# A change to a kernel

A Trainium2 kernel in raw Bass. Each change is traced through the code before it is run; then its result is given, and at the end why.

## The reference

~~~python
import numpy as np
import jax
import jax.numpy as jnp
def _softmax(x, axis=-1):
    return jax.nn.softmax(x, axis=axis)
def _gelu(x):
    return jax.nn.gelu(x, approximate=True)
def _silu(x):
    return jax.nn.silu(x)
def _sigmoid(x):
    return jax.nn.sigmoid(x)
def _layernorm(x, axis=-1, eps=1e-05):
    m = jnp.mean(x, axis=axis, keepdims=True)
    v = jnp.var(x, axis=axis, keepdims=True)
    return (x - m) / jnp.sqrt(v + eps)
def _scatter_add(tgt, idx, src, axis=0):
    return tgt.at[idx].add(src)
def _segment_sum(src, seg, n):
    return jax.ops.segment_sum(src, seg, n)
kernel_name = 'mk_adaln_ffn_d1_seqx_r2_3c370b'
def setup_inputs(seed: int=0):
    np.random.seed(seed)
    _w = jnp.asarray
    def _rec_inputs():
        import jax
        import jax.numpy as jnp
        _rk = jax.random.key(seed)
        x = -0.0003929 + 0.9999 * jax.random.normal(jax.random.fold_in(_rk, 1), (128, 128, 512), jnp.float32)
        _lenS = 128 - jax.random.randint(jax.random.fold_in(_rk, 7), (128,), 0, max(1, 128 // 4) + 1, jnp.int32)
        _lenS2 = 128 - jax.random.randint(jax.random.fold_in(_rk, 8), (128,), 0, max(1, 128 // 4) + 1, jnp.int32)
        itok_B_0_63 = jax.random.randint(jax.random.fold_in(_rk, 11), (128,), 0, 64, jnp.int32)
        return (x, itok_B_0_63)
    x, itok_B_0_63 = _rec_inputs()
    def _L0_cond_setup():
        import jax, jax.numpy as jnp
        import numpy as np
        NUM_CATEGORIES = 64
        INPUT_DIM = 512
        HIDDEN_DIM = 512
        B = 128
        S = 64
        key = jax.random.key(seed)
        kx, kc, kw = jax.random.split(key, 3)
        x = jax.random.normal(kx, (B, S, INPUT_DIM), dtype=jnp.float32)
        cat_ids = jax.random.randint(kc, (B,), 0, NUM_CATEGORIES, dtype=jnp.int32)
        W = 0.02 * jax.random.normal(kw, (NUM_CATEGORIES, INPUT_DIM, HIDDEN_DIM), dtype=jnp.float32)
        b = jnp.zeros((NUM_CATEGORIES, HIDDEN_DIM), dtype=jnp.float32)
        return {'x': x, 'cat_ids': cat_ids, 'W': W, 'b': b}
    _L0_cond_all = _L0_cond_setup()
    _L0_cond_in = {k: v for k, v in _L0_cond_all.items() if k in ('W', 'b')}
    del _L0_cond_all
    def _L0_ffn_setup():
        import jax, jax.numpy as jnp
        import numpy as np
        EPS = 1e-08
        key = jax.random.key(seed)
        kx, kw = jax.random.split(key)
        x = jax.random.normal(kx, (8, 2048, 512), dtype=jnp.float32)
        weight = jax.random.normal(kw, (512, 512), dtype=jnp.float32) * (1.0 / np.sqrt(512))
        return {'x': x, 'weight': weight}
    _L0_ffn_all = _L0_ffn_setup()
    _L0_ffn_in = {k: v for k, v in _L0_ffn_all.items() if k in ('weight',)}
    del _L0_ffn_all
    return {'x': x, 'itok_B_0_63': itok_B_0_63, 'L0_cond_W': _L0_cond_in['W'], 'L0_cond_b': _L0_cond_in['b'], 'L0_ffn_weight': _L0_ffn_in['weight']}
def reference(x, itok_B_0_63, L0_cond_W, L0_cond_b, L0_ffn_weight):
    import jax
    import jax.numpy as jnp
    def _L0_cond_ref(x, cat_ids, W, b):
        import jax, jax.numpy as jnp
        import numpy as np
        NUM_CATEGORIES = 64
        INPUT_DIM = 512
        HIDDEN_DIM = 512
        B = 128
        S = 64
        selected_W = W[cat_ids]
        selected_b = b[cat_ids]
        out = jnp.einsum('bsd,bdh->bsh', x, selected_W) + selected_b[:, None, :]
        return out
    def _L0_ffn_ref(x, weight):
        import jax, jax.numpy as jnp
        import numpy as np
        EPS = 1e-08
        w_scale = jnp.mean(jnp.abs(weight)) + EPS
        u = weight / w_scale
        w_quant = u + jax.lax.stop_gradient(jnp.clip(jnp.round(u), -1.0, 1.0) - u)
        a_scale = jnp.max(jnp.abs(x), axis=-1, keepdims=True) + EPS
        z = jnp.clip(x / a_scale * 127.0, -128.0, 127.0)
        a_quant = z + jax.lax.stop_gradient(jnp.round(z) - z)
        y = jnp.einsum('bsi,oi->bso', a_quant, w_quant)
        y = y * (w_scale * a_scale / 127.0)
        return y
    x = x + _L0_ffn_ref(_L0_cond_ref(x, itok_B_0_63, L0_cond_W, L0_cond_b), L0_ffn_weight)
    return x
_drawn_inputs = setup_inputs
def setup_inputs(seed=0):
    import zlib
    import numpy as np
    out = dict(_drawn_inputs(seed))
    spreads = {'L0_cond_b': (0.0, 0.1)}
    factors = {}
    for name, (base, spread) in spreads.items():
        noise = np.random.default_rng([zlib.crc32(name.encode()), seed]).standard_normal(out[name].shape)
        drawn = base * np.exp(spread * noise) if base else spread * noise
        out[name] = jnp.asarray(drawn.astype(out[name].dtype))
    for name, factor in factors.items():
        out[name] = (out[name] * factor).astype(out[name].dtype)
    return out
~~~

## The kernel

This version passes the check below. Parts that the changes do not touch are left out, as marked.

~~~python
import concourse.bass as bass
from concourse import mybir
from contextlib import ExitStack
F32 = mybir.dt.float32
F32R = mybir.dt.float32r
BF16 = mybir.dt.bfloat16
I32 = mybir.dt.int32
I8 = mybir.dt.int8
ALU = mybir.AluOpType
ACT = mybir.ActivationFunctionType
AX = mybir.AxisListType
P = 128
EPS = 1e-8
LEVELS = 127.0
NEW, W_OFFSET, RAW_OFFSET, CATEGORY, XT_ELEMENT, ROWS_ELEMENT, COLUMNS = 0, 1, 2, 3, 4, 5, 8
SEED_OFFSET, HI_NEW, HI_OFFSET, HI_RAW, HI_OUT, HI_COLUMNS = 0, 1, 2, 3, 4, 8
CAT_COLUMNS = 4
def adaln_ffn(nc, x, x_t, itok, cond_wb, ffn_t, out):
    B, S, D = x.shape
    C, _, W_ROW = cond_wb.shape
    O, KD = D, D // P
    KH = ffn_t.shape[1] // O
    H, W_FREE = KH * P, KD * KH * P
    assert B == P and S == P and W_ROW == W_FREE + H
    U = 8
    W_RING, XT_RING, Q_RING, STAT_RING = 4, 4, 4, 4
    COND_BANKS, PS_RING = 4, 2
    LO_AHEAD, HI_AHEAD, W_AHEAD, XT_AHEAD, ROWS_AHEAD = 3, 4, 6, 5, 1
    X_AHEAD, SEED_AHEAD, T_BEHIND, Y_BEHIND, STORE_BEHIND = 2, 3, 2, 3, 4
    PIECES = 2
    PIECE = W_FREE // PIECES
    BUSY, BUSY_BEHIND = 20, 4
    ctx = ExitStack()
    with ctx:
        def sb(name, shape, dt=F32):
            return ctx.enter_context(nc.sbuf_tensor("sb_" + name, shape, dt))
        def sem(name):
            return ctx.enter_context(nc.semaphore(name))
        w_raw = sb("w_raw", [P, W_RING * W_ROW])
        w_hi = sb("w_hi", [P, W_RING * W_FREE], F32R)
        w_lo = sb("w_lo", [P, W_RING * W_FREE], F32R)
        x_rows = sb("x_rows", [P, U, D])
        xT_raw = sb("xT_raw", [P, XT_RING, D])
        xT_hi = sb("xT_hi", [P, XT_RING, D], F32R)
        xT_lo = sb("xT_lo", [P, XT_RING, D], F32R)
        a_rounded = sb("a_rounded", [P, Q_RING, H], I8)
        aT = sb("aT", [P, Q_RING, H], BF16)
        absmax = sb("absmax", [P, STAT_RING])
        a_step = sb("a_step", [P, STAT_RING])
        a_inv = sb("a_inv", [P, STAT_RING])
        y_scale = sb("y_scale", [P, STAT_RING])
        ident = sb("ident", [P, P])
        ones = sb("ones", [P, P])
        zeros = sb("zeros", [P, H], BF16)
        free_index = sb("free_index", [P, P])
        part_index = sb("part_index", [P, 1])
        cat_row_i = sb("cat_row_i", [P, B], I32)
        cat_col_i = sb("cat_col_i", [P, 1], I32)
        cat_row = sb("cat_row", [P, B])
# ... lines 60 to 77 left out
        cat_col_bf = sb("cat_col_bf", [P, 1], BF16)
        part_index_bf = sb("part_index_bf", [P, 1], BF16)
        n_cats_below = sb("n_cats_below", [P, 1], I32)
        slots = sb("slots", [P, 1], I32)
        w_offset_col = sb("w_offset_col", [P, 1], BF16)
        raw_offset_col = sb("raw_offset_col", [P, 1], BF16)
        table = sb("table", [1, B + W_AHEAD, COLUMNS], I32)
        act_table = sb("act_table", [1, B + HI_AHEAD + STORE_BEHIND, HI_COLUMNS], I32)
        ffn_raw = sb("ffn_raw", [P, KH * O])
        ffn_abs = sb("ffn_abs", [P, KH * O], BF16)
        ffn_sum = sb("ffn_sum", [P, 1])
        w_scale = sb("w_scale", [P, 1])
        w_step = sb("w_step", [P, 1])
        half_up = sb("half_up", [P, 1])
        half_down = sb("half_down", [P, 1])
        ffn_minus = sb("ffn_minus", [P, KH * O], BF16)
        ffnT = sb("ffnT", [P, KH, O], BF16)
        marks = sb("marks", [P, 1])
        def ps(name, dt=F32, n=512):
            return ctx.enter_context(nc.psum_tensor("ps_" + name, [P, n], dt))
        cond_ps = [ps(f"cond{n}") for n in range(COND_BANKS)]
        y_ps = [ps(f"y{n}") for n in range(PS_RING)]
        aT_ps = [ps(f"aT{n}") for n in range(PS_RING)]
        last_halves = (y_ps[(B - 1) % PS_RING], cond_ps[0])
        cat_row_loaded = sem("cat_row_loaded")
        cat_col_loaded = sem("cat_col_loaded")
        ffn_loaded = sem("ffn_loaded")
        w0_loaded = [sem(f"w0_loaded{k}") for k in range(KD)]
        bias0_loaded = sem("bias0_loaded")
        xT_loaded = [sem(f"xT_loaded{n}") for n in range(XT_RING)]
        rows_loaded = [sem(f"rows_loaded{n}") for n in range(U)]
        w_loaded = [sem(f"w_loaded{n}") for n in range(U)]
        w_half_loaded = [sem(f"w_half_loaded{n}") for n in range(U)]
        stored = [sem(f"stored{n}") for n in range(U)]
        consts_done = sem("consts_done")
        start_dve = sem("start_dve")
        first_cat_loaded = sem("first_cat_loaded")
        first_there = sem("first_there")
        next_there = sem("next_there")
        firsts_there = sem("firsts_there")
# ... lines 118 to 143 left out
        cond_mm_done = sem("cond_mm_done")
        absmax_done = sem("absmax_done")
        a_step_done = sem("a_step_done")
        a_inv_done = sem("a_inv_done")
        y_scale_done = sem("y_scale_done")
        a_rounded_done = sem("a_rounded_done")
        aT_done = sem("aT_done")
        aT_moved = sem("aT_moved")
        y_mm_done = sem("y_mm_done")
        y_done = sem("y_done")
        block = ctx.enter_context(nc.Block())
        def row_of(eng, step, first, n):
            _, values = nc.values_load_multi_w_load_instructions(
                table[0:1, bass.ds(step, 1), first:first + n].rearrange("a s c -> a (s c)"),
                engines=[eng.engine], skip_runtime_bounds_check_because=
                "the table's entries are clamped or ranks among 128 when it is computed")
            return values
        def bounded(eng, value, most):
            return nc.s_assert_within(value, 0, most, skip_runtime_bounds_check_because=
                                      "the table's entries are clamped categories, ranks and slots")
        def w_slot(eng, step):
            new, offset = row_of(eng, step, NEW, 2)
            return bounded(eng, new, 1), bounded(eng, offset, (W_RING - 1) * W_FREE)
        def w_raw_slot(eng, step):
            new, offset, raw = row_of(eng, step, NEW, 3)
            return (bounded(eng, new, 1), bounded(eng, offset, (W_RING - 1) * W_FREE),
                    bounded(eng, raw, (W_RING - 1) * W_ROW))
        def over_steps(eng, body):
            for u in range(U):
                body(0, u, True, False)
            with eng.Fori(1, B // U - 1) as group:
                r0 = eng.snap(group * U)
                for u in range(U):
                    body(r0, u, False, False)
            for u in range(U):
                body(B - U, u, False, True)
        def xT_landed(step, n):
            return (step - n) * (16 // XT_RING) + 16
        def rows_landed(step, n):
            return (step - n) * (16 // U) + 16
        def w_landed(step, n):
            return (step - n) * (16 // U) + (0 if n == 0 else 16)
        @block.sync
        def _(sp):
            sp.dma_start(first_cat_i[:, :], itok[0:1].rearrange("(a b) -> a b", a=1)).then_inc(first_cat_loaded, 16)
            sp.dma_start(cat_row_i[:, :], itok.rearrange("(a b) -> a b", a=1).to_broadcast([P, B])).then_inc(cat_row_loaded, 16)
            sp.dma_start(xT_raw[:, 0, :], x_t[0, :, :]).then_inc(xT_loaded[0], 16)
            sp.dma_start(cat_col_i[:, :], itok.rearrange("(p a) -> p a", a=1)).then_inc(cat_col_loaded, 16)
            def load_xT(element, n):
                sp.dma_start(xT_raw[:, n, :],
                             x_t[bass.ds(element, 1), :, :].rearrange("a p f -> (a p) f")).then_inc(xT_loaded[n], 16)
            def load_rows(element, n):
                sp.dma_start(x_rows[:, n, :],
                             x[bass.ds(element, 1), :, :].rearrange("a s d -> (a s) d")).then_inc(rows_loaded[n], 16)
            def load_w(new, _, raw, category, n, freed):
                new = bounded(sp, new, 1)
                raw = bounded(sp, raw, (W_RING - 1) * W_ROW)
                category = bounded(sp, category, C - 1)
                with sp.If(new > 0):
                    if freed is not None:
                        sp.wait_ge(w_lo_done, freed * PIECES)
                        sp.sem_inc(raw_freed, 1)
                        sp.wait_ge(bias_seeded, freed)
                    sp.dma_start(w_raw[:, bass.ds(raw, PIECE)],
                                 cond_wb[bass.ds(category, 1), :, 0:PIECE].rearrange("c p f -> (c p) f"),
                                 ).then_inc(w_half_loaded[n], 16)
                    sp.dma_start(w_raw[:, bass.ds(raw + PIECE, W_ROW - PIECE)],
                                 cond_wb[bass.ds(category, 1), :, PIECE:W_ROW].rearrange("c p f -> (c p) f"),
                                 ).then_inc(w_loaded[n], 16)
                with sp.Else():
                    sp.sem_inc(w_half_loaded[n], 16)
                    sp.sem_inc(w_loaded[n], 16)
# ... lines 216 to 224 left out
                         cond_wb[bass.ds(category, 1), :, W_FREE:W_ROW].rearrange("c p f -> (c p) f")).then_inc(bias0_loaded, 16)
            sp.wait_ge(next_there, 1)
            _, (element,) = nc.values_load_multi_w_load_instructions(
                next_element[0:1, 0:1], engines=[sp.engine], skip_runtime_bounds_check_because="an element among 128")
            load_xT(bounded(sp, element, B - 1), 1)
            sp.dma_start(ffn_raw[:, :], ffn_t[:, :]).then_inc(ffn_loaded, 16)
            sp.dma_start(x_rows[:, 0, :], x[0, :, :]).then_inc(rows_loaded[0], 16)
            def xT_of(row):
                (element,) = row_of(sp, row, XT_ELEMENT, 1)
                return bounded(sp, element, B - 1)
            sp.wait_ge(elements_done, 3)
            for step in range(2, XT_RING):
                load_xT(xT_of(step + W_AHEAD - XT_AHEAD), step)
            sp.wait_ge(table_done, 1)
            for step in range(1, W_RING):
                load_w(*row_of(sp, step, NEW, 4), step, None)
            for step in range(W_RING, W_AHEAD):
# ... lines 242 to 248 left out
                if ahead >= XT_RING:
                    sp.wait_ge(x_lo_done, ahead - XT_RING + 1)
                    load_xT(bounded(sp, row[XT_ELEMENT], B - 1), ahead % XT_RING)
            def body(r0, u, first, last):
                r = r0 + u
                row = row_of(sp, r + W_AHEAD, NEW, ROWS_ELEMENT + 1)
                if not last or u + XT_AHEAD < U:
                    sp.wait_ge(x_lo_done, r + XT_AHEAD - XT_RING + 1)
                    load_xT(bounded(sp, row[XT_ELEMENT], B - 1), (u + XT_AHEAD) % XT_RING)
                if not last or u + ROWS_AHEAD < U:
                    n = (u + ROWS_AHEAD) % U
                    if not first or u + ROWS_AHEAD >= U:
                        sp.wait_ge(stored[n], rows_landed(r + ROWS_AHEAD - U, n))
                    load_rows(bounded(sp, row[ROWS_ELEMENT], B - 1), n)
                if not last or u + W_AHEAD < U:
                    load_w(*row[0:4], (u + W_AHEAD) % U, r + W_AHEAD - W_RING)
            over_steps(sp, body)
            elements = []
            for step in range(B - STORE_BEHIND, B):
                _, (element,) = nc.values_load_multi_w_load_instructions(
                    act_table[0:1, step + HI_AHEAD + STORE_BEHIND:step + HI_AHEAD + STORE_BEHIND + 1,
                              HI_OUT:HI_OUT + 1].rearrange("a s c -> a (s c)"),
                    engines=[sp.engine], skip_runtime_bounds_check_because="an element among 128")
                elements.append(bounded(sp, element, B - 1))
            for step in range(B - STORE_BEHIND, B):
                element = elements[step - B + STORE_BEHIND]
                for half in range(2 if step == B - 1 else 1):
                    first, end = (half * O // 2, (half + 1) * O // 2) if step == B - 1 else (0, O)
                    sp.wait_ge(y_done, step + 1 + half)
                    sp.dma_start(out[bass.ds(element, 1), :, first:end].rearrange("a s o -> (a s) o"),
                                 x_rows[:, step % U, first:end]).then_inc(stored[step % U], 16)
            for n in range(U):
                sp.wait_ge(stored[n], 16 * (B // U) + (16 if n == U - 1 else 0))
        @block.gpsimd
        def _(pool):
            pool.memset(zeros[:, :], 0.0).then_inc(consts_done, 1)
            pool.iota(free_index[:, :], [[1, P]], base=0, channel_multiplier=0,
                      allow_small_or_imprecise_dtypes=True).then_inc(consts_done, 1)
            pool.iota(part_index[:, :], [[1, 1]], base=0, channel_multiplier=1,
                      allow_small_or_imprecise_dtypes=True).then_inc(consts_done, 1)
            pool.memset(ident[:, :], 1.0).then_inc(consts_done, 1)
            pool.wait_ge(consts_done, 4)
            pool.affine_select(out=ident[:, :], in_=ident[:, :], compare_op=ALU.is_equal, fill=0.0,
                               base=0, pattern=[[-1, P]], channel_multiplier=1).then_inc(consts_done, 1)
            pool.memset(table[:, :, :], 0).then_inc(consts_done, 1)
            pool.memset(act_table[:, :, :], 0).then_inc(consts_done, 1)
            pool.memset(ones[:, :], 1.0).then_inc(consts_done, 1)
            def split_x_high(step, n):
                m = n % XT_RING
                pool.wait_ge(xT_loaded[m], xT_landed(step, m))
                pool.sem_inc(x_taken, 1)
                pool.tensor_copy(xT_hi[:, m, :], xT_raw[:, m, :]).then_inc(x_hi_done, 1)
            def split_x_low(step, n):
                m = n % XT_RING
                pool.wait_ge(x_hi_done, step + 1)
                pool.tensor_tensor(xT_lo[:, m, :], xT_raw[:, m, :], xT_hi[:, m, :].bitcast(F32),
                                   ALU.subtract).then_inc(x_lo_done, 1)
            split_x_high(0, 0)
            split_x_low(0, 0)
            for k in range(0, KD, 2):
                pool.wait_ge(w0_hi_done, k + 1)
                pool.tensor_tensor(w_lo[:, k * H:(k + 1) * H], w_raw[:, k * H:(k + 1) * H],
                                   w_hi[:, k * H:(k + 1) * H].bitcast(F32), ALU.subtract).then_inc(w0_lo_pool_done, 1)
# ... lines 312 to 315 left out
            def body(r0, u, first, last):
                r = r0 + u
                pool.wait_ge(cond_mm_done, r + 1)
                if not last or u + X_AHEAD < U:
                    split_x_low(r + X_AHEAD, (u + X_AHEAD) % U)
                s = u % STAT_RING
                if first and u == 0:
                    pool.wait_ge(ffn_scaled, 1)
                pool.wait_ge(absmax_done, r + 1)
                pool.sem_inc(absmax_taken, 1)
                pool.tensor_scalar(y_scale[:, s:s + 1], absmax[:, s:s + 1], EPS, w_step[:, 0:1],
                                   ALU.add, ALU.mult).then_inc(y_scale_done, 1)
                if not last or u + X_AHEAD + 1 < U:
                    split_x_high(r + X_AHEAD + 1, (u + X_AHEAD + 1) % U)
            over_steps(pool, body)
        @block.scalar
        def _(act):
            def act_row(step):
                _, (seeded, new, offset, raw, element) = nc.values_load_multi_w_load_instructions(
                    act_table[0:1, bass.ds(step, 1), 0:HI_OUT + 1].rearrange("a s c -> a (s c)"),
                    engines=[act.engine], skip_runtime_bounds_check_because=
                    "the table's entries are flags, places in rings, and elements among 128, when it is computed")
                return (bounded(act, seeded, (W_RING - 1) * W_ROW), bounded(act, new, 1),
                        bounded(act, offset, (W_RING - 1) * W_FREE), bounded(act, raw, (W_RING - 1) * W_ROW),
                        bounded(act, element, B - 1))
            def seed(raw, n):
                act.activation(cond_ps[n % COND_BANKS][:, :], w_raw[:, bass.ds(raw + W_FREE, H)],
                               ACT.Copy).then_inc(bias_seeded, 1)
            def split_high(new, offset, raw, step, n):
                with act.If(new > 0):
                    for piece in range(PIECES):
                        act.wait_ge((w_half_loaded[n], w_loaded[n])[piece], w_landed(step, n))
                        at = offset + piece * PIECE
                        act.activation(w_hi[:, bass.ds(at, PIECE)], w_raw[:, bass.ds(raw + piece * PIECE, PIECE)],
                                       ACT.Copy).then_inc(w_hi_done, 1)
                with act.Else():
                    if type(step) is not int or step > 1:
                        act.wait_ge(w_hi_done, (step - 1) * PIECES)
                    act.sem_inc(w_hi_done, PIECES)
            act.wait_ge(consts_done, 1)
            act.activation(marks[:, 0:1], zeros[:, 0:1], ACT.Abs)
            def w0_high(k):
                act.wait_ge(w0_loaded[k], 16)
                act.activation(w_hi[:, k * H:(k + 1) * H], w_raw[:, k * H:(k + 1) * H],
                               ACT.Copy).then_inc(w0_hi_done, 1)
            for k in range(KD):
                w0_high(k)
            act.wait_ge(consts_done, 7)
            act.wait_ge(elements_mm_done, 1)
            for column, behind in ((XT_ELEMENT, W_AHEAD - XT_AHEAD), (ROWS_ELEMENT, W_AHEAD - ROWS_AHEAD)):
                act.activation(table[:, behind:behind + B, column], y_ps[1][0:1, 0:B],
                               ACT.Copy).then_inc(elements_done, 1)
            act.activation(act_table[:, HI_AHEAD + STORE_BEHIND:HI_AHEAD + STORE_BEHIND + B, HI_OUT], y_ps[1][0:1, 0:B],
                           ACT.Copy).then_inc(elements_done, 1)
            act.wait_ge(table_done, 1)
            for step in range(1, SEED_AHEAD):
# ... lines 372 to 374 left out
                if step == 1:
                    act.wait_ge(banks_opened, COND_BANKS - 2)
                    act.wait_ge(bias0_loaded, 16)
                seed(seeded, step)
# ... lines 379 to 381 left out
            act.activation(act_table[:, HI_AHEAD - SEED_AHEAD:HI_AHEAD - SEED_AHEAD + B, SEED_OFFSET], table[:, 0:B, RAW_OFFSET],
                           ACT.Copy).then_inc(act_table_done, 1)
            act.activation(act_table[:, 0:B, HI_NEW:HI_RAW + 1], table[:, 0:B, NEW:RAW_OFFSET + 1],
                           ACT.Copy).then_inc(act_table_done, 1)
            act.wait_ge(act_table_done, 2)
            for step in range(1, HI_AHEAD):
                _, new, offset, raw, _ = act_row(step)
                split_high(new, offset, raw, step, step)
            def store(element, step, n):
                act.wait_ge(y_done, step + 1)
                act.dma_start(out[bass.ds(element, 1), :, :].rearrange("a s o -> (a s) o"),
                              x_rows[:, n, :]).then_inc(stored[n], 16)
            def move(step, n, first):
                act.wait_ge(aT_done, step + 1)
                if not first or n >= Q_RING:
                    act.wait_ge(y_mm_done, step - Q_RING + 1)
                packed = aT_ps[n % PS_RING][:, 0:P].bitcast(I8)
                act.activation(aT[:, n % Q_RING, :].rearrange("p (k s) -> p k s", k=KH),
                               packed.rearrange("p (s k) -> p k s", k=KH), ACT.Copy).then_inc(aT_moved, 1)
            def body(r0, u, first, last):
                r = r0 + u
                seeded, new, offset, raw, element = act_row(r + HI_AHEAD)
                if not last or u + SEED_AHEAD < U:
                    n = (u + SEED_AHEAD) % U
                    act.wait_ge(w_loaded[n], w_landed(r + SEED_AHEAD, n))
                    if first and u + SEED_AHEAD == COND_BANKS - 1:
                        act.wait_ge(banks_opened, COND_BANKS - 1)
                    if not first or u + SEED_AHEAD >= COND_BANKS:
                        act.wait_ge(a_rounded_done, r + SEED_AHEAD - COND_BANKS + 1)
                    seed(seeded, n)
                if not first or u >= T_BEHIND:
                    move(r - T_BEHIND, (u - T_BEHIND) % U, first)
                if not first or u >= Q_RING:
                    act.wait_ge(aT_done, r - Q_RING + 1)
                act.wait_ge(a_inv_done, r + 1)
                act.activation(a_rounded[:, u % Q_RING, :], cond_ps[u % COND_BANKS][:, :], ACT.Copy,
                               scale=a_inv[:, u % STAT_RING:u % STAT_RING + 1]).then_inc(a_rounded_done, 1)
                if not first or u >= STORE_BEHIND:
                    store(element, r - STORE_BEHIND, (u - STORE_BEHIND) % U)
                if last and u == U - 1:
                    for n in range(U - T_BEHIND, U):
                        move(B - U + n, n, False)
                if not last or u + HI_AHEAD < U:
                    split_high(new, offset, raw, r + HI_AHEAD, (u + HI_AHEAD) % U)
            over_steps(act, body)
        @block.vector
        def _(dve):
            begun = [0]
            def begin(instruction):
                begun[0] += 1
                instruction.then_inc(start_dve, 1)
            def done():
                dve.wait_ge(start_dve, begun[0])
# ... lines 435 to 437 left out
            begin(dve.tensor_scalar(cat_row[:, :], cat_row_i[:, :], 0.0, float(C - 1), ALU.max, ALU.min))
            dve.wait_ge(consts_done, 5)
            done()
            begin(dve.scalar_tensor_tensor(key_base[:, :], cat_row[:, :], float(B), free_index[:, :], ALU.mult, ALU.add))
# ... lines 442 to 463 left out
            def w0_low(k):
                dve.wait_ge(w0_hi_done, k + 1)
                dve.tensor_tensor(w_lo[:, k * H:(k + 1) * H], w_raw[:, k * H:(k + 1) * H],
                                  w_hi[:, k * H:(k + 1) * H].bitcast(F32), ALU.subtract).then_inc(w0_lo_done, 1)
# ... lines 468 to 477 left out
            dve.wait_ge(table_mm_done, 1)
            dve.wait_ge(consts_done, 6)
            dve.tensor_copy(table[:, 0:B, 0:CAT_COLUMNS],
                            cond_ps[COND_BANKS - 1][0:1, :].rearrange("a (b c) -> a b c", c=CAT_COLUMNS)).then_inc(table_done, 1)
            w0_low(3)
            def split_low(new, offset, raw, step):
                with dve.If(new > 0):
                    for piece in range(PIECES):
                        at = offset + piece * PIECE
                        dve.wait_ge(w_hi_done, (step - 1) * PIECES + piece + 1)
                        dve.tensor_tensor(w_lo[:, bass.ds(at, PIECE)], w_raw[:, bass.ds(raw + piece * PIECE, PIECE)],
                                          w_hi[:, bass.ds(at, PIECE)].bitcast(F32), ALU.subtract).then_inc(w_lo_done, 1)
                with dve.Else():
                    if type(step) is not int or step > 1:
                        dve.wait_ge(w_lo_done, (step - 1) * PIECES)
                    dve.sem_inc(w_lo_done, PIECES)
            dve.wait_ge(table_done, 1)
            split_low(*w_raw_slot(dve, 1), 1)
            def ternary_begin():
                dve.wait_ge(ffn_sum_mm_done, 1)
                begin(dve.tensor_scalar(w_scale[:, :], y_ps[0][:, 8:9], 1.0 / (O * H), EPS, ALU.mult, ALU.add))
                done()
                begin(dve.tensor_scalar(half_up[:, :], w_scale[:, :], 0.5, None, ALU.mult))
                begin(dve.tensor_scalar(half_down[:, :], w_scale[:, :], -0.5, None, ALU.mult))
                dve.tensor_scalar(w_step[:, :], w_scale[:, :], 1.0 / LEVELS, None, ALU.mult).then_inc(ffn_scaled, 1)
                done()
                dve.tensor_scalar(ffn_minus[:, :], ffn_raw[:, :], half_down[:, 0:1], None,
                                  ALU.is_lt).then_inc(ffn_minus_done, 1)
            def ternary_end():
                dve.wait_ge(ffn_minus_done, 1)
                dve.scalar_tensor_tensor(ffnT[:, :, :].rearrange("p k o -> p (k o)"), ffn_raw[:, :], half_up[:, 0:1],
                                         ffn_minus[:, :], ALU.is_gt, ALU.subtract).then_inc(ffn_ternary, 1)
            def result(step, n):
                s = n % STAT_RING
                dve.wait_ge(y_mm_done, step + 1)
                dve.wait_ge(y_scale_done, step + 1)
                dve.wait_ge(rows_loaded[n], rows_landed(step, n))
                dve.scalar_tensor_tensor(x_rows[:, n, :], y_ps[n % PS_RING][:, :], y_scale[:, s:s + 1],
                                         x_rows[:, n, :], ALU.mult, ALU.add).then_inc(y_done, 1)
            def body(r0, u, first, last):
                r = r0 + u
                s = u % STAT_RING
                if not last and not (first and u == 0) or last and u + LO_AHEAD < U:
                    new, offset, raw = w_raw_slot(dve, r + LO_AHEAD)
                dve.wait_ge(cond_mm_done, r + 1)
                if first and u == 0:
                    dve.wait_ge(bias0_loaded, 16)
                    dve.tensor_tensor(cond_ps[0][:, :], cond_ps[0][:, :], w_raw[:, W_FREE:W_ROW], ALU.add).then_inc(bias0_added, 1)
                    dve.wait_ge(bias0_added, 1)
                dve.tensor_reduce(absmax[:, s:s + 1], cond_ps[u % COND_BANKS][:, :], AX.X, ALU.max,
                                  apply_absolute_value=True).then_inc(absmax_done, 1)
                dve.wait_ge(absmax_done, r + 1)
                dve.tensor_scalar(a_step[:, s:s + 1], absmax[:, s:s + 1], EPS, 1.0 / LEVELS,
                                  ALU.add, ALU.mult).then_inc(a_step_done, 1)
                dve.wait_ge(a_step_done, r + 1)
                dve.reciprocal(a_inv[:, s:s + 1], a_step[:, s:s + 1]).then_inc(a_inv_done, 1)
                if first and u == 0:
                    for step in range(2, LO_AHEAD):
                        split_low(*w_raw_slot(dve, step), step)
                    ternary_begin()
                    new, offset, raw = w_raw_slot(dve, LO_AHEAD)
                elif first and u == 1:
                    ternary_end()
                elif not first or u >= Y_BEHIND:
                    result(r - Y_BEHIND, (u - Y_BEHIND) % U)
                if not last or u + LO_AHEAD < U:
                    split_low(new, offset, raw, r + LO_AHEAD)
            over_steps(dve, body)
            for u in range(U - Y_BEHIND, U - 1):
                result(B - U + u, u)
            dve.wait_ge(y_scale_done, B)
            dve.wait_ge(rows_loaded[U - 1], rows_landed(B - 1, U - 1))
            s = (B - 1) % STAT_RING
            for half in range(2):
                dve.wait_ge(y_mm_done, B + half)
                dve.scalar_tensor_tensor(x_rows[:, U - 1, half * O // 2:(half + 1) * O // 2], last_halves[half][:, 0:O // 2],
                                         y_scale[:, s:s + 1], x_rows[:, U - 1, half * O // 2:(half + 1) * O // 2],
                                         ALU.mult, ALU.add).then_inc(y_done, 1)
        @block.tensor
        def _(pe):
            def open_bank(n):
                pe.matmul(cond_ps[n][:, :], zeros[:, 0:P], zeros[:, :], start=True, stop=True,
                          skip_group_check=True).then_inc(banks_opened, 1)
            pe.wait_ge(consts_done, 1)
            for n in range(1, COND_BANKS - 1):
                open_bank(n)
            for _ in range(BUSY):
                pe.matmul(cond_ps[0][:, :], zeros[:, 0:P], zeros[:, :], start=True, stop=True)
            pe.wait_ge(placed, 1)
            pe.matmul(y_ps[1][0:1, 0:B], part_index_bf[:, 0:1], place[:, :], start=True, stop=True).then_inc(elements_mm_done, 1)
            table_ps = cond_ps[COND_BANKS - 1][0:1, :].rearrange("a (b c) -> a b c", c=CAT_COLUMNS)
            pe.wait_ge(firsts_there, 1)
            pe.matmul(y_ps[0][:, 0:1], later_cat[:, :], is_first[:, :], start=True, stop=True).then_inc(counts_mm_done, 1)
            pe.matmul(table_ps[:, :, NEW], is_first[:, 0:1], place[:, :], start=True, stop=False, skip_group_check=True)
            pe.matmul(table_ps[:, :, CATEGORY], cat_col_bf[:, 0:1], place[:, :], start=False, stop=False, skip_group_check=True)
            def rest_of_table():
                pe.wait_ge(offsets_there, 1)
                pe.matmul(table_ps[:, :, W_OFFSET], w_offset_col[:, 0:1], place[:, :], start=False, stop=False, skip_group_check=True)
                pe.matmul(table_ps[:, :, RAW_OFFSET], raw_offset_col[:, 0:1], place[:, :], start=False, stop=True,
                          skip_group_check=True).then_inc(table_mm_done, 1)
            for _ in range(BUSY_BEHIND):
                pe.matmul(cond_ps[0][:, :], zeros[:, 0:P], zeros[:, :], start=True, stop=True)
            rest_of_table()
            def second_product(step, n, first):
                pe.wait_ge(aT_moved, step + 1)
                if first and n == 0:
                    pe.wait_ge(ffn_ternary, 1)
                if not first or n >= PS_RING:
                    pe.wait_ge(y_done, step - PS_RING + 1)
                for k in range(KH):
                    last_mm = pe.matmul(y_ps[n % PS_RING][:, :], aT[:, n % Q_RING, k * P:(k + 1) * P],
                                        ffnT[:, k, :], start=(k == 0), stop=(k == KH - 1))
                last_mm.then_inc(y_mm_done, 1)
            def a_transpose(step, n, first):
                pe.wait_ge(a_rounded_done, step + 1)
                if first and n == 0:
                    pe.wait_ge(consts_done, 5)
                if not first or n >= PS_RING:
                    pe.wait_ge(aT_moved, step - PS_RING + 1)
                pe.transpose(aT_ps[n % PS_RING][:, 0:P], a_rounded[:, n % Q_RING, :].bitcast(F32),
                             ident[:, :]).then_inc(aT_done, 1)
            def body(r0, u, first, last):
                r = r0 + u
                start = first and u == 0
                if start:
                    offset = 0
                else:
                    _, offset = w_slot(pe, r)
                pe.wait_ge(x_lo_done, r + 1)
                if not start:
                    pe.wait_ge(bias_seeded, r)
                n = u % XT_RING
                for k in range(KD):
                    if start:
                        pe.wait_ge((w0_lo_pool_done, w0_lo_done)[k % 2], k // 2 + 1)
                    elif k * PIECES % KD == 0:
                        pe.wait_ge(w_lo_done, (r - 1) * PIECES + k * PIECES // KD + 1)
                    x_hi_k = xT_hi[:, n, k * P:(k + 1) * P]
                    x_lo_k = xT_lo[:, n, k * P:(k + 1) * P]
                    w_hi_k = w_hi[:, bass.ds(offset + k * H, H)]
                    w_lo_k = w_lo[:, bass.ds(offset + k * H, H)]
                    ps_cond = cond_ps[u % COND_BANKS][:, :]
                    pe.matmul(ps_cond, x_hi_k, w_hi_k, start=(start and k == 0), stop=False, skip_group_check=True)
                    pe.matmul(ps_cond, x_hi_k, w_lo_k, start=False, stop=False, skip_group_check=True)
                    last_mm = pe.matmul(ps_cond, x_lo_k, w_hi_k, start=False, stop=(k == KD - 1), skip_group_check=True)
                last_mm.then_inc(cond_mm_done, 1)
                if start:
                    pe.wait_ge(table_done, 1)
                    open_bank(COND_BANKS - 1)
                if first and u == 1:
                    pe.wait_ge(ffn_summed, 1)
                    pe.wait_ge(consts_done, 8)
                    pe.matmul(y_ps[0][:, 8:9], ones[:, :], ffn_sum[:, :], start=True, stop=True).then_inc(ffn_sum_mm_done, 1)
                if not first or u >= T_BEHIND:
                    a_transpose(r - T_BEHIND, (u - T_BEHIND) % U, first)
                if not first or u >= Y_BEHIND:
                    second_product(r - Y_BEHIND, (u - Y_BEHIND) % U, first)
                if last and u == U - 1:
                    a_transpose(r - 1, u - 1, False)
                    second_product(r - 2, u - 2, False)
                    a_transpose(r, u, False)
                    second_product(r - 1, u - 1, False)
                    pe.wait_ge(aT_moved, r + 1)
                    pe.wait_ge(y_done, r - PS_RING + 1)
                    for half in range(2):
                        for k in range(KH):
                            last_mm = pe.matmul(last_halves[half][:, 0:O // 2], aT[:, u % Q_RING, k * P:(k + 1) * P],
                                                ffnT[:, k, half * O // 2:(half + 1) * O // 2], start=(k == 0), stop=(k == KH - 1))
                        last_mm.then_inc(y_mm_done, 1)
            over_steps(pe, body)
def kernel(x, itok_B_0_63, L0_cond_W, L0_cond_b, L0_ffn_weight):
# ... lines 649 to 652 left out
    x, w, ffn = np.asarray(x), np.asarray(L0_cond_W), np.asarray(L0_ffn_weight)
    B, S, D = x.shape
    C, _, H = w.shape
    O = ffn.shape[0]
    x_t = x.reshape(B, S, D // P, P).transpose(0, 3, 2, 1).reshape(B, P, D // P * S)
    w_rows = w.reshape(C, D // P, P, H).transpose(0, 2, 1, 3).reshape(C, P, D // P * H)
    b_rows = np.broadcast_to(np.asarray(L0_cond_b)[:, None, :], (C, P, H))
    wb_rows = np.concatenate([w_rows, b_rows], axis=2)
    ffn_rows = ffn.T.reshape(P, H // P * O)
    arrays, args = {}, []
    given = {"x": x, "x_t": x_t, "itok": itok_B_0_63, "cond_wb": wb_rows, "ffn_t": ffn_rows}
    for name, a in given.items():
        a = np.ascontiguousarray(a)
        arrays[name] = a
        args.append(nc.dram_tensor(name, a.shape, mybir.dt.from_np(a.dtype), kind="ExternalInput").ap())
    out = nc.dram_tensor("out", x.shape, mybir.dt.float32, kind="ExternalOutput").ap()
# ... lines 669 to 671 left out
~~~

## The check

Each version is built for the chip and then run in the instruction-level simulator with its race detector on. The run must end, and the outputs must be finite and agree with the reference within bounds. A version can fail by a data race, a semaphore race, a deadlock, NaN or inf, wrong values, a read of memory that it has not written, or a refusal by the build. The simulator fills memory that was never written with NaN and refuses most reads of bytes that still belong to an earlier tile.

## Change 1, to the kernel above

~~~diff
--- before.py
+++ after.py
@@ -24,9 +24,9 @@
     assert B == P and S == P and W_ROW == W_FREE + H
     U = 8
     W_RING, XT_RING, Q_RING, STAT_RING = 4, 4, 4, 4
-    COND_BANKS, PS_RING = 4, 2
-    LO_AHEAD, HI_AHEAD, W_AHEAD, XT_AHEAD, ROWS_AHEAD = 3, 4, 6, 5, 1
-    X_AHEAD, SEED_AHEAD, T_BEHIND, Y_BEHIND, STORE_BEHIND = 2, 3, 2, 3, 4
+    COND_BANKS, PS_RING = 4, 4
+    LO_AHEAD, HI_AHEAD, W_AHEAD, XT_AHEAD = 3, 4, 6, 5
+    X_AHEAD, SEED_AHEAD, T_BEHIND, MOVE_BEHIND, Y_BEHIND, STORE_BEHIND, ROWS_BEHIND = 2, 3, 1, 4, 5, 6, 2
     PIECES = 2
     PIECE = W_FREE // PIECES
     BUSY, BUSY_BEHIND = 20, 4
@@ -44,11 +44,12 @@
         xT_hi = sb("xT_hi", [P, XT_RING, D], F32R)
         xT_lo = sb("xT_lo", [P, XT_RING, D], F32R)
         a_rounded = sb("a_rounded", [P, Q_RING, H], I8)
+        a_pairs = sb("a_pairs", [P, Q_RING, H], I8)
         aT = sb("aT", [P, Q_RING, H], BF16)
         absmax = sb("absmax", [P, STAT_RING])
         a_step = sb("a_step", [P, STAT_RING])
         a_inv = sb("a_inv", [P, STAT_RING])
-        y_scale = sb("y_scale", [P, STAT_RING])
+        y_scale = sb("y_scale", [P, U])
         ident = sb("ident", [P, P])
         ones = sb("ones", [P, P])
         zeros = sb("zeros", [P, H], BF16)
@@ -81,7 +82,7 @@
         slots = sb("slots", [P, 1], I32)
         w_offset_col = sb("w_offset_col", [P, 1], BF16)
         raw_offset_col = sb("raw_offset_col", [P, 1], BF16)
-        table = sb("table", [1, B + W_AHEAD, COLUMNS], I32)
+        table = sb("table", [1, B + W_AHEAD + ROWS_BEHIND, COLUMNS], I32)
         act_table = sb("act_table", [1, B + HI_AHEAD + STORE_BEHIND, HI_COLUMNS], I32)
         ffn_raw = sb("ffn_raw", [P, KH * O])
         ffn_abs = sb("ffn_abs", [P, KH * O], BF16)
@@ -97,7 +98,6 @@
             return ctx.enter_context(nc.psum_tensor("ps_" + name, [P, n], dt))
         cond_ps = [ps(f"cond{n}") for n in range(COND_BANKS)]
         y_ps = [ps(f"y{n}") for n in range(PS_RING)]
-        aT_ps = [ps(f"aT{n}") for n in range(PS_RING)]
         last_halves = (y_ps[(B - 1) % PS_RING], cond_ps[0])
         cat_row_loaded = sem("cat_row_loaded")
         cat_col_loaded = sem("cat_col_loaded")
@@ -108,6 +108,7 @@
         rows_loaded = [sem(f"rows_loaded{n}") for n in range(U)]
         w_loaded = [sem(f"w_loaded{n}") for n in range(U)]
         w_half_loaded = [sem(f"w_half_loaded{n}") for n in range(U)]
+        pairs_landed = [sem(f"pairs_landed{n}") for n in range(Q_RING)]
         stored = [sem(f"stored{n}") for n in range(U)]
         consts_done = sem("consts_done")
         start_dve = sem("start_dve")
@@ -147,7 +148,8 @@
         a_inv_done = sem("a_inv_done")
         y_scale_done = sem("y_scale_done")
         a_rounded_done = sem("a_rounded_done")
-        aT_done = sem("aT_done")
+        rounded_taken = sem("rounded_taken")
+        pairs_freed = sem("pairs_freed")
         aT_moved = sem("aT_moved")
         y_mm_done = sem("y_mm_done")
         y_done = sem("y_done")
@@ -181,6 +183,8 @@
             return (step - n) * (16 // XT_RING) + 16
         def rows_landed(step, n):
             return (step - n) * (16 // U) + 16
+        def pairs_there(step, n):
+            return (step - n) * (16 // Q_RING) + 16
         def w_landed(step, n):
             return (step - n) * (16 // U) + (0 if n == 0 else 16)
         @block.sync
@@ -228,7 +232,12 @@
                 next_element[0:1, 0:1], engines=[sp.engine], skip_runtime_bounds_check_because="an element among 128")
             load_xT(bounded(sp, element, B - 1), 1)
             sp.dma_start(ffn_raw[:, :], ffn_t[:, :]).then_inc(ffn_loaded, 16)
-            sp.dma_start(x_rows[:, 0, :], x[0, :, :]).then_inc(rows_loaded[0], 16)
+            def transpose_pairs(step, n):
+                q = n % Q_RING
+                sp.wait_ge(a_rounded_done, step + 1)
+                sp.sem_inc(rounded_taken, 1)
+                sp.dma_start_transpose(a_pairs[:, q, :].bitcast(BF16).rearrange("p (b s) -> p b s", s=S),
+                                       a_rounded[:, q, :].bitcast(BF16)).then_inc(pairs_landed[q], 16)
             def xT_of(row):
                 (element,) = row_of(sp, row, XT_ELEMENT, 1)
                 return bounded(sp, element, B - 1)
@@ -252,17 +261,29 @@
             def body(r0, u, first, last):
                 r = r0 + u
                 row = row_of(sp, r + W_AHEAD, NEW, ROWS_ELEMENT + 1)
+                if not first or u >= T_BEHIND:
+                    if not first or u - T_BEHIND >= Q_RING:
+                        sp.wait_ge(aT_moved, r - T_BEHIND - Q_RING + 1)
+                        sp.sem_inc(pairs_freed, 1)
+                    transpose_pairs(r - T_BEHIND, (u - T_BEHIND) % U)
                 if not last or u + XT_AHEAD < U:
                     sp.wait_ge(x_lo_done, r + XT_AHEAD - XT_RING + 1)
                     load_xT(bounded(sp, row[XT_ELEMENT], B - 1), (u + XT_AHEAD) % XT_RING)
-                if not last or u + ROWS_AHEAD < U:
-                    n = (u + ROWS_AHEAD) % U
-                    if not first or u + ROWS_AHEAD >= U:
-                        sp.wait_ge(stored[n], rows_landed(r + ROWS_AHEAD - U, n))
+                if not first or u >= ROWS_BEHIND:
+                    n = (u - ROWS_BEHIND) % U
+                    if not first:
+                        sp.wait_ge(stored[n], rows_landed(r - ROWS_BEHIND - U, n))
                     load_rows(bounded(sp, row[ROWS_ELEMENT], B - 1), n)
                 if not last or u + W_AHEAD < U:
                     load_w(*row[0:4], (u + W_AHEAD) % U, r + W_AHEAD - W_RING)
             over_steps(sp, body)
+            for step in range(B - ROWS_BEHIND, B):
+                (element,) = row_of(sp, step + W_AHEAD + ROWS_BEHIND, ROWS_ELEMENT, 1)
+                sp.wait_ge(stored[step % U], rows_landed(step - U, step % U))
+                load_rows(bounded(sp, element, B - 1), step % U)
+            for step in range(B - T_BEHIND, B):
+                sp.wait_ge(aT_moved, step - Q_RING + 1)
+                transpose_pairs(step, step % U)
             elements = []
             for step in range(B - STORE_BEHIND, B):
                 _, (element,) = nc.values_load_multi_w_load_instructions(
@@ -323,7 +344,7 @@
                     pool.wait_ge(ffn_scaled, 1)
                 pool.wait_ge(absmax_done, r + 1)
                 pool.sem_inc(absmax_taken, 1)
-                pool.tensor_scalar(y_scale[:, s:s + 1], absmax[:, s:s + 1], EPS, w_step[:, 0:1],
+                pool.tensor_scalar(y_scale[:, u:u + 1], absmax[:, s:s + 1], EPS, w_step[:, 0:1],
                                    ALU.add, ALU.mult).then_inc(y_scale_done, 1)
                 if not last or u + X_AHEAD + 1 < U:
                     split_x_high(r + X_AHEAD + 1, (u + X_AHEAD + 1) % U)
@@ -362,7 +383,7 @@
                 w0_high(k)
             act.wait_ge(consts_done, 7)
             act.wait_ge(elements_mm_done, 1)
-            for column, behind in ((XT_ELEMENT, W_AHEAD - XT_AHEAD), (ROWS_ELEMENT, W_AHEAD - ROWS_AHEAD)):
+            for column, behind in ((XT_ELEMENT, W_AHEAD - XT_AHEAD), (ROWS_ELEMENT, W_AHEAD + ROWS_BEHIND)):
                 act.activation(table[:, behind:behind + B, column], y_ps[1][0:1, 0:B],
                                ACT.Copy).then_inc(elements_done, 1)
             act.activation(act_table[:, HI_AHEAD + STORE_BEHIND:HI_AHEAD + STORE_BEHIND + B, HI_OUT], y_ps[1][0:1, 0:B],
@@ -392,12 +413,12 @@
                 act.dma_start(out[bass.ds(element, 1), :, :].rearrange("a s o -> (a s) o"),
                               x_rows[:, n, :]).then_inc(stored[n], 16)
             def move(step, n, first):
-                act.wait_ge(aT_done, step + 1)
+                act.wait_ge(pairs_landed[n % Q_RING], pairs_there(step, n % Q_RING))
                 if not first or n >= Q_RING:
                     act.wait_ge(y_mm_done, step - Q_RING + 1)
-                packed = aT_ps[n % PS_RING][:, 0:P].bitcast(I8)
-                act.activation(aT[:, n % Q_RING, :].rearrange("p (k s) -> p k s", k=KH),
-                               packed.rearrange("p (s k) -> p k s", k=KH), ACT.Copy).then_inc(aT_moved, 1)
+                act.activation(aT[:, n % Q_RING, :].rearrange("p (b t s) -> p b t s", t=2, s=S),
+                               a_pairs[:, n % Q_RING, :].rearrange("p (b s t) -> p b t s", t=2, s=S),
+                               ACT.Copy).then_inc(aT_moved, 1)
             def body(r0, u, first, last):
                 r = r0 + u
                 seeded, new, offset, raw, element = act_row(r + HI_AHEAD)
@@ -409,17 +430,15 @@
                     if not first or u + SEED_AHEAD >= COND_BANKS:
                         act.wait_ge(a_rounded_done, r + SEED_AHEAD - COND_BANKS + 1)
                     seed(seeded, n)
-                if not first or u >= T_BEHIND:
-                    move(r - T_BEHIND, (u - T_BEHIND) % U, first)
-                if not first or u >= Q_RING:
-                    act.wait_ge(aT_done, r - Q_RING + 1)
+                if not first or u >= MOVE_BEHIND:
+                    move(r - MOVE_BEHIND, (u - MOVE_BEHIND) % U, first)
                 act.wait_ge(a_inv_done, r + 1)
                 act.activation(a_rounded[:, u % Q_RING, :], cond_ps[u % COND_BANKS][:, :], ACT.Copy,
                                scale=a_inv[:, u % STAT_RING:u % STAT_RING + 1]).then_inc(a_rounded_done, 1)
                 if not first or u >= STORE_BEHIND:
                     store(element, r - STORE_BEHIND, (u - STORE_BEHIND) % U)
                 if last and u == U - 1:
-                    for n in range(U - T_BEHIND, U):
+                    for n in range(U - MOVE_BEHIND, U):
                         move(B - U + n, n, False)
                 if not last or u + HI_AHEAD < U:
                     split_high(new, offset, raw, r + HI_AHEAD, (u + HI_AHEAD) % U)
@@ -508,11 +527,10 @@
                 dve.scalar_tensor_tensor(ffnT[:, :, :].rearrange("p k o -> p (k o)"), ffn_raw[:, :], half_up[:, 0:1],
                                          ffn_minus[:, :], ALU.is_gt, ALU.subtract).then_inc(ffn_ternary, 1)
             def result(step, n):
-                s = n % STAT_RING
                 dve.wait_ge(y_mm_done, step + 1)
                 dve.wait_ge(y_scale_done, step + 1)
                 dve.wait_ge(rows_loaded[n], rows_landed(step, n))
-                dve.scalar_tensor_tensor(x_rows[:, n, :], y_ps[n % PS_RING][:, :], y_scale[:, s:s + 1],
+                dve.scalar_tensor_tensor(x_rows[:, n, :], y_ps[n % PS_RING][:, :], y_scale[:, n:n + 1],
                                          x_rows[:, n, :], ALU.mult, ALU.add).then_inc(y_done, 1)
             def body(r0, u, first, last):
                 r = r0 + u
@@ -547,7 +565,7 @@
                 result(B - U + u, u)
             dve.wait_ge(y_scale_done, B)
             dve.wait_ge(rows_loaded[U - 1], rows_landed(B - 1, U - 1))
-            s = (B - 1) % STAT_RING
+            s = U - 1
             for half in range(2):
                 dve.wait_ge(y_mm_done, B + half)
                 dve.scalar_tensor_tensor(x_rows[:, U - 1, half * O // 2:(half + 1) * O // 2], last_halves[half][:, 0:O // 2],
@@ -588,14 +606,6 @@
                     last_mm = pe.matmul(y_ps[n % PS_RING][:, :], aT[:, n % Q_RING, k * P:(k + 1) * P],
                                         ffnT[:, k, :], start=(k == 0), stop=(k == KH - 1))
                 last_mm.then_inc(y_mm_done, 1)
-            def a_transpose(step, n, first):
-                pe.wait_ge(a_rounded_done, step + 1)
-                if first and n == 0:
-                    pe.wait_ge(consts_done, 5)
-                if not first or n >= PS_RING:
-                    pe.wait_ge(aT_moved, step - PS_RING + 1)
-                pe.transpose(aT_ps[n % PS_RING][:, 0:P], a_rounded[:, n % Q_RING, :].bitcast(F32),
-                             ident[:, :]).then_inc(aT_done, 1)
             def body(r0, u, first, last):
                 r = r0 + u
                 start = first and u == 0
@@ -628,15 +638,11 @@
                     pe.wait_ge(ffn_summed, 1)
                     pe.wait_ge(consts_done, 8)
                     pe.matmul(y_ps[0][:, 8:9], ones[:, :], ffn_sum[:, :], start=True, stop=True).then_inc(ffn_sum_mm_done, 1)
-                if not first or u >= T_BEHIND:
-                    a_transpose(r - T_BEHIND, (u - T_BEHIND) % U, first)
                 if not first or u >= Y_BEHIND:
                     second_product(r - Y_BEHIND, (u - Y_BEHIND) % U, first)
                 if last and u == U - 1:
-                    a_transpose(r - 1, u - 1, False)
-                    second_product(r - 2, u - 2, False)
-                    a_transpose(r, u, False)
-                    second_product(r - 1, u - 1, False)
+                    for behind in range(Y_BEHIND - 1, 0, -1):
+                        second_product(r - behind, u - behind, False)
                     pe.wait_ge(aT_moved, r + 1)
                     pe.wait_ge(y_done, r - PS_RING + 1)
                     for half in range(2):
@@ -658,7 +664,7 @@
     w_rows = w.reshape(C, D // P, P, H).transpose(0, 2, 1, 3).reshape(C, P, D // P * H)
     b_rows = np.broadcast_to(np.asarray(L0_cond_b)[:, None, :], (C, P, H))
     wb_rows = np.concatenate([w_rows, b_rows], axis=2)
-    ffn_rows = ffn.T.reshape(P, H // P * O)
+    ffn_rows = ffn.T.reshape(H // (2 * P), P, 2, O).transpose(1, 0, 2, 3).reshape(P, H // P * O)
     arrays, args = {}, []
     given = {"x": x, "x_t": x_t, "itok": itok_B_0_63, "cond_wb": wb_rows, "ffn_t": ffn_rows}
     for name, a in given.items():
~~~

### Trace

1. The hunks, in order.
- Constants: `PS_RING` 4, `T_BEHIND` 1, `MOVE_BEHIND` 4, `Y_BEHIND` 5, `STORE_BEHIND` 6, `ROWS_BEHIND` 2.
- New `a_pairs` [128, 4, 512] int8; `y_scale` gets 8 columns; `table` gets 136 rows.
- `aT_ps` removed; `y_ps` has four banks.
- Semaphores: `pairs_landed[0..3]`, `rounded_taken`, `pairs_freed` added, `aT_done` removed; `pairs_there` added.
- Sync: `transpose_pairs`; early `x_rows` load removed; rows loaded two steps behind; two tail loops.
- GpSimd: `y_scale[:, u]`.
- Scalar: `ROWS_ELEMENT` offset 8; `move` reads `a_pairs`; the `aT_done` wait removed.
- Vector: `y_scale[:, n]`, `s = U - 1`.
- Tensor: `a_transpose` removed; tail loop of `second_product`.
- Host: `ffn_rows` reordered.

2. Space and operands. PSUM holds 4 + 4 banks, which is 8. SBUF grows by about 2 KiB per partition; the total cannot be formed, since lines 60 to 77 are left out. The Trainium skill, "DMA: Bandwidth & Descriptors", requires a DMA transpose to come from a hardware queue, use a 2-byte dtype, write SBUF, and have partitions in multiples of 16 and 32-byte alignment. Sync issues it, both sides are `bitcast(BF16)`, 128 partitions, slots 512 bytes apart. The page warns of two transposing streams; only sync transposes. `move` now reads int8 from SBUF and writes bf16.

3. Layout. Taking the 3-D destination as two 128×128 blocks, word `b*128+p` of row s lands at `a_pairs[p, b, s]` and holds h = 256b + 2p + t. `move` reorders `(b s t)` to `(b t s)`, so chunk k = 2b + t. The host's `reshape(2, P, 2, O).transpose(1, 0, 2, 3)` puts h = 256b + 2p + t at `ffnT[p, 2b+t]`. These agree. The body of `dma_start_transpose` is not printed.

4. Is `a_rounded` overwritten under the transpose, now that `act.wait_ge(aT_done, r - Q_RING + 1)` is gone? At r = 4 the write goes to slot 0, and `move(0)` ahead of it waits `pairs_landed[0] >= 16`, the completion of transpose 0. At r = 61: slot 1, `move(57)` waits (57−1)·4 + 16 = 240, the fifteenth transpose into slot 1. At r = 127: slot 3, `move(123)` waits 496. `MOVE_BEHIND == Q_RING` covers it. The read is guarded by `sp.wait_ge(a_rounded_done, step + 1)`.

5. `a_pairs` and `aT` reuse. At r = 5 sync waits `aT_moved >= 1` and then transposes step 4 into slot 0. The tail waits `aT_moved >= 124` for step 127. One transpose per `pairs_landed` semaphore is in flight. `move(4)` waits `y_mm_done >= 1` before it rewrites `aT` slot 0.

6. Rows and stores. `row[ROWS_ELEMENT]` at row r + 6 holds element r − 2 with offset 8, as `load_rows` needs; the tail reads rows 134 and 135 of 136. At r = 8, n = 6, the wait is `stored[6] >= rows_landed(-2, 6)` = 0 and slot 6 is fresh. At r = 10 it is `stored[0] >= 16`. For step 126 it is (118−6)·2 + 16 = 240, the fifteenth store of slot 6. Sync stores steps 122 to 127, so the final counts remain 256, and 272 for slot 7.

7. `y_scale` slot u is rewritten at r + 8 behind `absmax_done >= r + 9`. Vector issued `result(r)` in body r + 5, and body r + 8 waits on `cond_mm_done` and reduces later on its in-order queue. Completion is also signalled: `second_product(r+4)`, which precedes nothing GpSimd waits on at that point, does not help. Another chain does: store r in scalar body r + 6 waits `y_done >= r + 1`; that body's successor r + 7 issues nothing the matmuls of r + 8 need except `split_high`, but `w_hi_done` for step r + 10 is later still. The order therefore rests on vector's own reduce in body r + 8, three bodies and several semaphore waits after the read. That is a thin closure.

8. Cycles. Scalar body r needs transpose r − 4 (sync body r − 3) and `y_done >= r − 5` (vector body r − 1). Sync body r needs `a_rounded_done >= r`, `aT_moved >= r − 4` and `x_lo_done >= r + 2`, all from step r − 1. Tensor body r needs `w_lo_done` for step r, whose load is in sync body r − 6, and `aT_moved >= r − 4` from scalar body r − 1. `load_w` at r waits `bias_seeded >= r + 2`, from scalar body r − 1. In the tail, `move(124)` waits `y_mm_done >= 121`, `second_product(123)` waits `y_done >= 120`, and the halves wait `aT_moved >= 128` and `y_done >= 124`. All point backward, so no cycle forms.

9. Semaphore values are the next question: can different increments meet one wait? `split_high` increments `w_hi_done` from activations, or in the `Else` by `act.sem_inc(w_hi_done, PIECES)` after waiting for `(step - 1) * PIECES`; that is unchanged. `rounded_taken` and `pairs_freed` have no printed waiter. `y_done`, `y_mm_done` and `aT_moved` each have one in-order incrementer.

10. `y_ps` banks in the loop and tail. `second_product(step)` waits `y_done >= step − 3`, the read of the same bank four steps back. `last_halves[0]` is `y_ps[3]`, last read by `result(123)`, covered by `y_done >= 124`. `cond_ps[0]` was last read for step 124, covered by `aT_moved >= 128`. The start-up uses of `y_ps[0]` and `y_ps[1]` now meet their first `second_product` later than before.

11. Statistics rings of 4 slots, with the removed waits in mind. Vector writes `absmax[:, s]` at step r after `cond_mm_done >= r + 1` only; GpSimd read that slot at step r − 4. Before, `result(r − 4)` in vector body r − 1 waited `y_scale_done >= r − 3`. Now body r − 1 runs `result(r − 6)`, which waits only `y_scale_done >= r − 5`. Is there another chain? Matmuls of step r wait `x_lo_done >= r + 1`; `split_x_low(r)` is in GpSimd body r − 2, issued after the `tensor_scalar` of body r − 4. It waits `x_hi_done >= r + 1`, from body r − 3, also later on the same queue. The Trainium skill, "GPSIMD Engine Reference", says an instruction completes when all eight cores finish, and each core starts the next only after its share of the previous one. So `x_lo_done >= r + 1` implies the read at r − 4 is over. The same holds at r = 4 and r = 127. `a_inv` slot r: `seed(r)` waits `a_rounded_done >= r − 3`, and the matmuls wait `bias_seeded >= r`, which orders the scalar read of step r − 4.

12. Step 7 can be closed better. Tensor body r + 8's matmuls follow, in order, `second_product(r + 2)` of body r + 7, which waits only `y_done >= r − 1`, too low. But `seed(r + 10)` aside, scalar body r + 6 waits `y_done >= r + 1`, while `seed(r + 8)` is in body r + 5, too early. So the order does rest on vector: `absmax_done >= r + 9` comes from a later instruction of the queue that the Trainium skill, "PSUM — Partial Sum Buffer", calls strict FIFO, with waited completions in between.

13. No step reached a failure. The riskiest new access is the scalar write of `a_rounded` against the transpose's read, closed by `act.wait_ge(pairs_landed[n % Q_RING], ...)` in `move`. Residual risks rank as a build refusal of the 3-D SBUF-source transpose, then NaN bit patterns in the int8 pairs viewed as bf16, then the same-queue closures of steps 11 and 12. The forecast is a pass.

Verdict before the run: it passes the check (chance of passing: 62 in 100).

### Result

The version produced NaN or inf.

~~~text
NonfiniteError: sb_a_rounded has 183 nan elements, 0.5584716796875%
~~~

## Trying a fix

The message counts 183 NaN elements in `sb_a_rounded`, 0.5584716796875%. That share is 183 of 32768, or 128 × 256: one `a_rounded` slot of 512 bytes per partition, read as 2-byte elements. Only `a_rounded[:, q, :].bitcast(BF16)` in `transpose_pairs`, which change 1 adds, reads it so. The int8 values are finite, but a pair is a bf16 NaN when its upper byte is -1 or 127 and its lower byte is between -127 and -1. Step 13 listed this as a risk only. A repair can move the same pairs under a 2-byte type that has no NaN. Clipping values would change results, so both views become uint16. No other printed line views int8 as bf16.

~~~diff
--- before.py
+++ after.py
@@ -7,4 +7,5 @@
 I32 = mybir.dt.int32
 I8 = mybir.dt.int8
+U16 = mybir.dt.uint16
 ALU = mybir.AluOpType
 ACT = mybir.ActivationFunctionType
@@ -237,6 +238,6 @@
                 sp.wait_ge(a_rounded_done, step + 1)
                 sp.sem_inc(rounded_taken, 1)
-                sp.dma_start_transpose(a_pairs[:, q, :].bitcast(BF16).rearrange("p (b s) -> p b s", s=S),
-                                       a_rounded[:, q, :].bitcast(BF16)).then_inc(pairs_landed[q], 16)
+                sp.dma_start_transpose(a_pairs[:, q, :].bitcast(U16).rearrange("p (b s) -> p b s", s=S),
+                                       a_rounded[:, q, :].bitcast(U16)).then_inc(pairs_landed[q], 16)
             def xT_of(row):
                 (element,) = row_of(sp, row, XT_ELEMENT, 1)
~~~

Every uint16 pattern is a finite integer, so the transpose's source has no NaN, and the bytes, shapes, counts and space stay as they were. The new risk is a refusal by the build: the Trainium skill, "DMA: Bandwidth & Descriptors", lists bf16 and fp16 as the 2-byte types of one transpose path. A wrong block order in the three-dimensional destination, or a later race, could also have been hidden. The element size is unchanged, which favours a pass. Chance of passing: 73 in 100.

The patched version passed the check.

The run confirms that the NaN view stopped the version and that build and simulator accept uint16 here; the patched version was not run on a chip. The patch only quiets the check: `transpose_pairs` moves the same bytes in the same order, and the int8 data were never wrong. It gives up no overlap and no part of the change. The refusal that the forecast feared did not come.

## Why change 1 failed

The message names `sb_a_rounded`, not an instruction; its count of elements and the passing patch point to this transpose: NaN in its float-typed source is refused. Before the change, the `bitcast(F32)` into `pe.transpose` admitted such patterns too; why it passed is not printed.

Likely only the checker objects. The Trainium skill, "DMA: Bandwidth & Descriptors", describes this transpose as reordering without compute and lists only bf16 and fp16, yet the build accepted uint16. Neither form was run on a chip.

The trace in hindsight. Step 2 stopped short, though its statements about legality hold. It noted "both sides are `bitcast(BF16)`" and closed on legality alone, without asking whether the bytes would be finite under that type. Step 13 then named "NaN bit patterns in the int8 pairs viewed as bf16", but ranked it as a residual risk and never worked it out.

The printed code showed the NaN patterns, though not that the checker would refuse them here, since the F32 view into `pe.transpose` had passed with similar odds. `a_rounded` is declared `I8` and holds signed values scaled to ±127, and the check lists NaN as a failure. With a row's peak near 3.2 deviations, −1 has a chance near 1%, 127 near 0.1%, and a negative partner halves the sum. That gives about 180 NaN words a slot, on any schedule. "No step reached a failure" followed from skipping that sum.

The counts of steps 4 and 5 hold, and the patched version keeps their lines. Step 7 ties scalar body r + 7 to `w_hi_done` for step r + 10, but with `HI_AHEAD` at 4 that body splits step r + 11, and step r + 10 is split in body r + 6. Both are later than the matmuls of r + 8 need, so that remark's conclusion stands. The first-ranked risk, a build refusal of the transpose, did not occur.

To carry over. When a change views packed integer bytes as a float type to feed a DMA transpose, work out which byte pairs give an all-ones exponent and how often the data produce them. A legal dtype does not make the viewed values finite for the checker.
